# A change to a kernel

A Trainium2 kernel in raw Bass. Each change is traced through the code before it is run; then its result is given, and at the end why.

## The inputs

From the reference program:

~~~python
kernel_name = 'mk_adaln_d1_jaxref_r4_bd0e4c'
~~~

The reference program's inputs, by name, type and shape:

~~~text
L0_attn_hidden_states: float32 [4, 1024, 256]
L0_attn_Wq: float32 [256, 256]
L0_attn_Wk: float32 [256, 256]
L0_attn_Wv: float32 [256, 256]
L0_attn_Wg: float32 [256, 256]
L0_attn_Wo: float32 [256, 256]
L0_attn_lepe_w: float32 [256, 1, 5]
L0_attn_lepe_b: float32 [256]
L0_ffn_router_weight: float32 [32, 256]
L0_ffn_e_score_bias: float32 [32]
L0_ffn_gate_up_proj: float32 [32, 256, 256]
L0_ffn_down_proj: float32 [32, 256, 128]
L0_ffn_shared_gate_w: float32 [256, 256]
L0_ffn_shared_up_w: float32 [256, 256]
L0_ffn_shared_down_w: float32 [256, 256]
L0_c: float32 [4, 256]
L0_wmod: float32 [256, 1536]
~~~

## The kernel

This version passes the check below. Parts that the changes do not touch are left out, as marked.

~~~python
from contextlib import ExitStack
import numpy as np
import concourse.bass as bass
from concourse import mybir
F32 = mybir.dt.float32
I32 = mybir.dt.int32
U32 = mybir.dt.uint32
ALU = mybir.AluOpType
ACT = mybir.ActivationFunctionType
AX_X = mybir.AxisListType.X
PE, DVE, ACTE, SP = mybir.EngineType.PE, mybir.EngineType.DVE, mybir.EngineType.Activation, mybir.EngineType.SP
P = 128
B, S, D = 4, 1024, 256
H, DK = 8, 32
HW = DK // 2
C = D // P
HC = H // C
VW = P + 2
TILES = S // P
# ... lines 20 to 25 stand in the diff
TAPS = 5
PAD = TAPS // 2
E, I, TOPK = 32, 128, 6
WCOLS = C * 2 * I + D
# ... lines 30 to 37 left out
REGION = T + P
BLOCKS = T * TOPK // P + E
OUT_ROWS = TOPK * T
BUF = 8
# ... lines 42 to 48 stand in the diff
UNROLL = LAPS * BUF
DUO = 2
DUOS = BLOCKS // DUO
# ... lines 52 to 55 left out
PART = TPH
PARTS = NT // PART
# ... lines 58 to 68 stand in the diff
UNIT_LOADS = FIRST_UNIT * LAPS
def adaln_block_kernel(nc, x, w_q, w_k, w_v, w_g, w_o, lepe_w, lepe_b, w_router, e_bias, w_experts,
                       w_sg, w_su, w_sd, c_t, w_mod, rope_dim, consts, rank_consts, out):
    ctx = ExitStack()
    with ctx:
# ... lines 74 to 77 left out
        def sem(name):
            return ctx.enter_context(nc.semaphore(name))
        rows = nc.dram_tensor("expert_rows", ((E + 1) * REGION, ROW), F32, kind="Internal").ap()
        h2_cols = nc.dram_tensor("h2_cols", (PARTS - 2, P, C, HALF), F32, kind="Internal").ap()
        outs = nc.dram_tensor("expert_outs", (OUT_ROWS, D), F32, kind="Internal").ap()
        gate_rows = nc.dram_tensor("gate_rows", (1, B, 2, D), F32, kind="Internal").ap()
        ps_narrow = psum("ps_narrow", [P, 2, 512])
        ps_wide = psum("ps_wide", [P, 2, 2, 512])
        ps_kv = psum("ps_kv", [P, C, 512])
        x2 = sb("x2", [P, NT, D])
        mod_row = sb("mod_row", [P, B, 2, D])
        cst = sb("cst", [P, 2 * P + HC])
        ident = cst[:, 0:P]
        kv_mask = cst[:, P:2 * P]
        den_mask = cst[:, 2 * P:2 * P + HC]
        rcst = sb("rcst", [P, 2 * P + E + TILES + BLOCKS + 1])
        before = rcst[:, 0:P]
# ... lines 95 to 111 left out
        at = [0]
        def take(*shape, overlay=None, rows_=P):
            n = int(np.prod(shape))
            o = at[0] if overlay is None else overlay
            if overlay is None:
                at[0] += n
            assert o + n <= ARENA, (o, n)
            v = arena[0:rows_, o:o + n]
            if len(shape) == 2:
                v = v.rearrange("p (a b) -> p a b", a=shape[0])
            if len(shape) == 3:
                v = v.rearrange("p (a b c) -> p a b c", a=shape[0], b=shape[1])
            return v
        wall = take(E, WCOLS)
# ... lines 126 to 132 stand in the diff
        wv = take(C, D)
        wg = take(C, D)
        rdim = take(2, S)
        vt = take(C, S + 2 * PAD)
# ... lines 137 to 149 left out
        num = take(HALVES, C, HALF)
        gates4 = take(2, D, overlay=num_at, rows_=B)
        signs4 = take(2, D, overlay=num_at + 2 * D, rows_=B)
        qt = take(C, S)
        gt = take(C, S)
        lepe_at = at[0]
        lepe = take(C, S)
# ... lines 157 to 165 stand in the diff
        at[0] = max(at[0], wall_end)
        wr = take(C, E)
        mod_col = take(4 * C, B)
        h2t_at = at[0]
        h2t = take(C, S)
# ... lines 171 to 177 stand in the diff
        wmod = take(C, MOD, overlay=h2t_at)
        assert C * MOD <= C * S + TILES * D
# ... lines 180 to 194 left out
        mask, planes, not_first = (take(TILES, E) for _ in range(3))
        slot8 = take(TILES, 8)
        tok = take(TILES)
# ... lines 198 to 200 left out
        routing_end, at[0] = at[0], routing_at
# ... lines 202 to 204 left out
        at[0] = max(at[0], routing_end, blocks_end + C * HALF)
# ... lines 206 to 212 left out
        at[0] = max(at[0], ring_at + 2 * C * HALF)
# ... lines 214 to 230 left out
        mid = ([late[0], late[2]] + [take(C, HALF, overlay=h2_at + i * C * HALF) for i in range(2)]
               + [tail_in[1], take(C, HALF, overlay=h2_at)])
        rope_rows = take(2, TILES, HW, overlay=rope_at)
        moments = take(TPH, 6, overlay=rope_at + 2 * TILES * HW)
# ... lines 235 to 241 stand in the diff
        s_x_first, s_x_rest = [sem(f"s_x_first_in{hf}") for hf in range(HALVES)], sem("s_x_rest_in")
# ... lines 243 to 248 left out
        s_h2p = {i: sem(f"s_h2_part_in{i}") for i in range(PARTS) if i not in (2, 3)}
        s_out = sem("s_out_written")
        s_cond, s_mod_sums = sem("s_condition_silu"), sem("s_modulation_summed")
        s_gates, s_gates_out = sem("s_gates_bounded"), sem("s_gates_stored")
        s_mod_row, s_bcol = sem("s_mod_rows"), sem("s_mod_columns")
# ... lines 254 to 264 left out
        s_qk, s_qkread, s_vt, s_g = sem("s_qk_rotated"), sem("s_qk_read"), sem("s_vt_copied"), sem("s_g_copied")
# ... lines 266 to 275 stand in the diff
        s_x2 = sem("s_x2_added")
# ... lines 277 to 282 left out
        s_mask, s_rank, s_taken, s_slot = sem("s_chosen"), sem("s_ranked"), sem("s_ranks_taken"), sem("s_slots")
# ... lines 284 to 296 left out
        s_wgu = sem("s_block_weights_copied")
# ... lines 298 to 303 stand in the diff
        block = ctx.enter_context(nc.Block())
# ... lines 305 to 334 left out
        def _(sp):
            for hf in range(HALVES):
                sp.dma_start(x2[:, hf * TPH:(hf + 1) * TPH, :], x_v[0][:, hf * TPH:(hf + 1) * TPH, :]).then_inc(s_x_first[hf], 16)
            for dst, src in MOD_LOADS:
                sp.dma_start(dst, src).then_inc(s_w_mod, 16)
            for dst, src in PROJ_LOADS:
                sp.dma_start(dst, src).then_inc(s_w_proj, 16)
            for dst, src in GATE_LOADS:
                sp.dma_start(dst, src).then_inc(s_w_gates, 16)
            for dst, src in LOADS:
                sp.dma_start(dst, src).then_inc(s_w, 16)
            for b in range(1, B):
                sp.dma_start(x2[:, b * TILES:(b + 1) * TILES, :], x_v[b]).then_inc(s_x_rest, 16)
# ... lines 348 to 382 left out
            def write_padding(e):
                first = nc.values_load(pad_at[0:1, e:e + 1], engines=(SP,), min_val=0, max_val=E * REGION - P,
# ... lines 385 to 403 left out
            for b in range(B - 1):
                sp.wait_ge(s_scat[b], 16 * TILES * TOPK)
# ... lines 406 to 420 left out
            sp.wait_ge(s_scat[B - 1], 16 * TILES * TOPK)
# ... lines 422 to 428 left out
            for g in range(HALFWAY + 1, HALFWAY + 1 + BUF):
# ... lines 430 to 433 left out
                if g - HALFWAY - 1 < EARLY_IN:
# ... lines 435 to 456 stand in the diff
            last_out = nc.gpsimd.to_reg(OUT_ROWS - 1)
            def scatter_row(b, n):
                t, k = n // TOPK, n % TOPK
# ... lines 460 to 465 left out
            def wait_rows(b):
                pool.wait_ge(s_slot, b + 2)
                pool.wait_ge(s_hrow, 1 + (b + 1) * PAIRS)
            def scatter_through_round(b):
# ... lines 470 to 490 left out
                pool.wait_ge(s_gp, r * HALVES + 2)
# ... lines 492 to 508 stand in the diff
                pool.wait_ge(s_wo, r * HALVES + 2)
                scatter_rows(b, 46, TILES * TOPK)
# ... lines 511 to 554 left out
            for j in range(BLOCKS):
# ... lines 556 to 561 left out
                if j % EVERY == EVERY - 1 and n < TILES * TOPK:
# ... lines 563 to 569 stand in the diff
            def shared_silu(i):
                act.wait_ge(s_sg, i + 1)
                nc.scalar.activation(mid[i], ps_wide[:, 0], ACT.Silu).then_inc(s_sgs, 1)
            def norm_sums(norm, b, dump):
# ... lines 574 to 576 left out
                for t in range(TILES):
                    if norm == 1 and t % TPH == 0:
                        act.wait_ge(s_x2, b * HALVES + t // TPH + 1)
# ... lines 580 to 589 left out
                for t in range(TILES):
                    last = nc.scalar.activation(dump[:, t:t + 1, :], x2[:, b * TILES + t:b * TILES + t + 1, :], ACT.Square,
                                                bias=neg_mean[:, t:t + 1], accum_out=squares[:, t:t + 1])
# ... lines 593 to 600 left out
            def scaled(to, b, at_norm, done):
                for t in range(TILES):
                    col = slice(at_norm * TILES + t, at_norm * TILES + t + 1)
                    last = nc.scalar.activation(to[:, t:t + 1, :], x2[:, b * TILES + t:b * TILES + t + 1, :], ACT.Identity,
                                                bias=shifts[:, col], scale=rs_y[:, col])
# ... lines 606 to 615 left out
            for t in range(TPH):
                last = nc.scalar.activation(lepe_rows[:, t:t + 1, :], x2[:, t:t + 1, :], ACT.Square,
                                            bias=neg_means[:, t:t + 1], accum_out=sq[:, t:t + 1])
# ... lines 619 to 627 left out
            def body(b, front, back, follows):
                def copy_h1(b, p):
                    act.wait_ge(s_tr, b * PAIRS + p + 1)
                    for c in range(C):
                        last = nc.scalar.activation(h1t[:, c, p * 2 * P:(p + 1) * 2 * P],
                                                    ps_narrow[:, p % 2, c * 2 * P:(c + 1) * 2 * P], ACT.Identity,
                                                    bias=mod_col[:, c, b:b + 1], scale=mod_col[:, C + c, b:b + 1])
                    last.then_inc(s_h1, 1)
                def copy_v(hf):
                    act.wait_ge(s_kvt, b * HALVES + hf + 1)
                    nc.scalar.copy(v_sb[:, hf * TPH:(hf + 1) * TPH, :, 0:P],
                                   ps_kv[:].rearrange("p a (t c n) -> p (a t) c n", c=C, n=P)).then_inc(s_kvc, 1)
# ... lines 640 to 645 left out
                def copy_g(hf, slot):
                    act.wait_ge(s_gp, b * HALVES + hf + 1)
                    nc.scalar.copy(gt[:, :, hf * HALF:(hf + 1) * HALF], ps_wide[:, slot]).then_inc(s_g, 1)
                def copy_g_narrow():
                    act.wait_ge(s_gp, HALVES)
                    nc.scalar.copy(gt[:, :, HALF:S], ps_narrow[:]).then_inc(s_g, 1)
                if b == 0:
# ... lines 653 to 656 left out
                    nc.scalar.copy(rope_rows.rearrange("p i t n -> p (i t n)"), ps_kv[:, 0, 0:2 * TILES * HW]).then_inc(s_rope, 1)
# ... lines 658 to 665 left out
                def copy_h2(p):
# ... lines 667 to 670 left out
                    for c in range(C):
                        last = nc.scalar.activation(h2t[:, c, p * 2 * P:(p + 1) * 2 * P],
                                                    ps_narrow[:, p % 2, c * 2 * P:(c + 1) * 2 * P], ACT.Identity,
                                                    bias=mod_col[:, 2 * C + c, a:a + 1], scale=mod_col[:, 3 * C + c, a:a + 1])
# ... lines 675 to 678 left out
                def copy_rows(p):
                    if p == 0 and a >= 2:
                        act.wait_ge(s_scat[a - 2], 16 * TILES * TOPK)
# ... lines 682 to 693 stand in the diff
                if front:
# ... lines 695 to 701 left out
                if back:
                    second_norm(a)
                    if front:
                        copy_v(1)
                    else:
                        shared_silu(1)
# ... lines 708 to 718 stand in the diff
                if front and back:
                    copy_g(1, 1)
                if front and not back:
# ... lines 722 to 746 stand in the diff
                    copy_rows(3)
                if follows:
# ... lines 749 to 755 stand in the diff
            rounds(act, body)
            for i in range(2, BEFORE):
                shared_silu(i)
            def copy_rows_of(p):
                act.wait_ge(s_xbt, p + 1)
                nc.scalar.copy(xbt[:, p % 2, :], ps_narrow[:, p % 2]).then_inc(s_xbc, 1)
            def silu(p):
                if p < 2:
                    act.wait_ge(s_gu, p + 1)
                else:
                    act.wait_ge(s_y, p - 1)
# ... lines 767 to 774 left out
            def unit_silu(n):
                act.wait_ge(s_ug, n + 1)
                nc.scalar.activation(unit_mid, ps_kv[:, 0].rearrange("p (c n) -> p c n", c=C), ACT.Silu).then_inc(s_us, 1)
            act.wait_ge(s_slot, B + 1)
# ... lines 779 to 784 left out
            for p in range(DUOS):
                if p + 2 < DUOS:
                    act.wait_ge(s_xbt, p + 3)
                    copy_weights(p + 2)
                    copy_rows_of(p + 2)
# ... lines 790 to 803 stand in the diff
            pe.wait_ge(s_w_mod, WAIT_MOD)
# ... lines 805 to 817 left out
            def second_columns():
                for m in range(2 * C):
                    for c in range(C):
                        first = 3 * D + m * P
# ... lines 822 to 882 left out
            def body(b, front, back, follows):
# ... lines 884 to 904 left out
                def turn_rows(p):
                    if p == 1:
                        pe.wait_ge(s_lgm, b)
                    elif p == 2:
                        pe.wait_ge(s_hrow, 1 + a * PAIRS + 2)
                    elif p == 3 and front:
                        pe.wait_ge(s_taken, b + 1)
                    for i in range(2):
                        tok = slice((2 * p + i) * P, (2 * p + i + 1) * P)
                        for c in range(C):
                            last = nc.tensor.transpose(row_bank(p)[:, i * D + c * P:i * D + (c + 1) * P],
                                                       h2t[:, c, tok], ident)
                    last.then_inc(s_rowt, 1)
                def project_rows(w, lhs, hf, slot, done):
                    for i in range(TPH):
                        for c in range(C):
                            first = (hf * TPH + i) * P
# ... lines 922 to 949 left out
                def rank():
                    pe.wait_ge(s_mask, b)
# ... lines 952 to 967 stand in the diff
                    if p == 1:
                        pe.wait_ge(s_taken, b + 1)
                        if first:
                            pe.wait_ge(s_bcol, 2)
                    if p >= 2:
                        pe.wait_ge(s_h1, (b + 1) * PAIRS + p - 1)
                    turn(xhat, s_xhat, s_tr, (b + 1) * PAIRS, p)
                first = b == 0
# ... lines 976 to 1050 left out
                if not front:
                    for p in range(PAIRS):
                        turn_rows(p)
                    shared_down(1)
                    rank()
                    shared_up(2)
# ... lines 1057 to 1062 stand in the diff
                                      start=(t == 0), stop=(t == TILES - 1))
                    last.then_inc(s_kv, 1)
                    if back:
                        turn_rows(0)
                        turn_rows(1)
                    else:
                        second_columns()
                    pe.wait_ge(s_kvm, b + 1)
# ... lines 1071 to 1104 stand in the diff
                        turn_next(1)
                        if back:
                            turn_next(2)
# ... lines 1108 to 1133 left out
            def gate_up(p):
                pe.wait_ge(s_xbc, p + 1)
                bank = gate_up_bank(p)
                for i in range(DUO):
                    for half in range(2):
                        for c in range(C):
                            first = c * 2 * I + half * I
# ... lines 1141 to 1211 left out
            def sum_planes(n):
                if n >= 2:
                    pe.wait_ge(s_read, n - 1)
                shares = TAIL[n] in LAST
                pe.wait_ge(s_fin_pe[n], 16 * len(BY_PE[n]))
                for a in range(2):
                    for k in BY_PE[n]:
                        last = mm(summed[n % 2][:, a], ident, fin[n % FIN][k][:, 2 * a:2 * a + 2, :],
                                  start=(k == BY_PE[n][0]), stop=(k == BY_PE[n][-1] and not shares))
                if shares:
                    last = shared_down_onto(TAIL[n], summed[n % 2])
                last.then_inc(s_acc, 1)
            def shared_gate_up(i):
# ... lines 1225 to 1235 stand in the diff
            v = nc.vector
            linked = [0]
            def link(ins):
                ins.then_inc(s_link, 1)
                linked[0] += 1
                dve.wait_ge(s_link, linked[0])
            def alone():
                v.memset(spare_v[:], 0.0)
            def inverse_roots(lo, hi):
                both = slice(lo * TILES, hi * TILES)
                var, y, tmp = rs_v[:, both], rs_y[:, both], rs_t[:, both]
                link(v.tensor_scalar(var, sq[:, both], 1.0 / D, EPS, ALU.mult, ALU.add))
                link(v.tensor_scalar(y.bitcast(I32), var.bitcast(I32), -0.5, RSQRT_SEED, ALU.mult, ALU.add))
                for _ in range(3):
                    link(v.tensor_tensor(tmp, y, y, ALU.mult))
# ... lines 1251 to 1257 stand in the diff
            v.memset(not_first[:, :, 0:1], 0.0)
            v.memset(score[:, :, E:E + 2], SENTINEL).then_inc(s_slot, 1)
            v.memset(vt[:, :, 0:PAD], 0.0).then_inc(s_taken, 1)
            v.memset(vt[:, :, PAD + S:PAD + S + PAD], 0.0)
# ... lines 1262 to 1281 left out
            v.tensor_scalar(mod_col[:, C:2 * C, :], ps_narrow[:, 0, C * B:2 * C * B].rearrange("p (m b) -> p m b", b=B),
                            1.0, None, ALU.add).then_inc(s_bcol, 1)
            def bound_gates():
# ... lines 1285 to 1289 left out
                v.scalar_tensor_tensor(gates4, signs4, -1.0, gates4, ALU.add, ALU.mult).then_inc(s_gates, 1)
            def second_columns():
# ... lines 1292 to 1294 left out
                v.tensor_scalar(mod_col[:, 3 * C:4 * C, :], sums[:, C:2 * C], 1.0, None, ALU.add).then_inc(s_bcol, 1)
            def gate_of(n):
                return mod_row[:, n * PART // TILES, 1:2, :].to_broadcast([P, PART, D])
            def shared_mid(i):
                dve.wait_ge(s_sgs, i + 1)
                dve.wait_ge(s_su, i + 1)
                v.tensor_tensor(mid[i], mid[i], ps_wide[:, 1], ALU.mult).then_inc(s_sm, 1)
            def shared_add(i):
                dve.wait_ge(s_sd, i + 1)
                by_tile = ps_kv[:].rearrange("p a (t d) -> p (a t) d", d=D)
                part = x2[:, ORDER[i] * PART:(ORDER[i] + 1) * PART, :]
                link(v.tensor_tensor(by_tile, by_tile, gate_of(ORDER[i]), ALU.mult))
                v.tensor_tensor(part, part, by_tile, ALU.add).then_inc(s_sx, 1)
            def body(b, front, back, follows):
                a = b - 1
                def rotate_rows(hf, slot, n):
                    tiles = slice(hf * TPH, (hf + 1) * TPH)
# ... lines 1312 to 1372 left out
                def take_ranks():
                    dve.wait_ge(s_rank, b)
                    v.tensor_tensor(comb, ps_narrow[:, 1, 0:TILES * E].rearrange("p (t e) -> p t e", e=E),
                                    base1[:, None, :].to_broadcast(wide), ALU.add).then_inc(s_taken, 1)
                    dve.wait_ge(s_taken, b + 1)
                    link(v.tensor_tensor(comb, comb, mask, ALU.mult))
                def slots():
                    if a >= 2:
                        dve.wait_ge(s_scat[a - 2], 16 * TILES * TOPK)
                    slot_i = slots_i[a % 2]
                    v.tensor_copy(seen[:, 0, :], seen[:, TILES, :])
                    for t in range(TILES):
                        last = v.max(slot8[:, t, :], comb[:, t, :])
                    link(last)
                    v.tensor_scalar(slot_i[:, :, 0:TOPK], slot8[:, :, 0:TOPK], -1.0, None, ALU.add)
                    link(v.tensor_tensor(comb, prob, mask, ALU.mult))
                    link(v.tensor_reduce(psm, comb, AX_X, ALU.add))
                def rows_of_slots():
# ... lines 1391 to 1399 left out
                    v.tensor_scalar(tok, tok, float(S), None, ALU.add).then_inc(s_slot, 1)
                def convolve(taps):
                    for j in taps:
                        for c in range(C):
                            last = v.scalar_tensor_tensor(lepe[:, c], vt[:, c, j:j + S], lw[:, c, j:j + 1], lepe[:, c],
                                                          ALU.mult, ALU.add)
                        if j < TAPS - 1:
                            link(last)
# ... lines 1408 to 1436 stand in the diff
                if first:
# ... lines 1438 to 1443 left out
                    v.tensor_scalar(pad_row[:, D:ROW].rearrange("p (e n) -> p e n", n=2).bitcast(U32)[:, :, 1],
                                    pad_no.to_broadcast([P, E]), float(OUT_ROWS - T), None, ALU.add).then_inc(s_pad_row, 1)
# ... lines 1446 to 1449 left out
                    convolve(range(1, 2))
                    rotate(1, 1, 3, False)
                    rotate(1, 0, 4, True)
                    mask_kv()
# ... lines 1454 to 1464 stand in the diff
                    dve.wait_ge(s_squares[1], b)
                    if follows:
# ... lines 1467 to 1470 left out
                    convolve(range(1, 2))
                    rotate(1, 1, 3, True)
                    rotate(1, 0, 4, False)
# ... lines 1474 to 1483 stand in the diff
                    dve.wait_ge(s_squares[1], b)
# ... lines 1485 to 1491 left out
                    shared_mid(2)
                    slots()
                    rows_of_slots()
                if front:
# ... lines 1496 to 1501 stand in the diff
                        count_blocks(0, ps_narrow[:, 1])
# ... lines 1503 to 1505 left out
            def count_blocks(late_half, ps):
                dve.wait_ge(s_cnt, late_half + 1)
                ei = ecol_i[:, 2 * late_half:2 * late_half + 2]
                if late_half:
                    v.tensor_scalar(put_f[:], block_no[0:1, 0:UNROLL], -1.0, float(FULL + UNROLL - 1), ALU.mult, ALU.add)
                    link(v.tensor_tensor(pad_f[:], ps[0:1, E:2 * E], base1[0:1, :], ALU.add))
                    v.tensor_scalar(pad_at[:], pad_f[:], -1.0, None, ALU.add).then_inc(s_table, 1)
                link(v.tensor_scalar(ei[:, 0:1], ps[0:E, 0:1], float(P - 1 if late_half else 0), None, ALU.add))
                link(v.tensor_scalar(ei[:, 1:2], ei[:, 0:1], P.bit_length() - 1, None, ALU.arith_shift_right))
                if late_half:
                    link(v.tensor_copy(ecol[:, 3:4], ei[:, 1:2]))
                    v.tensor_tensor(ecol[:, 4:5], ecol[:, 3:4], ecol[:, 2:3], ALU.subtract).then_inc(s_nb, 1)
# ... lines 1518 to 1536 left out
            def make_table(late_half, ps):
                dve.wait_ge(s_find, late_half + 1)
                tab_f, to = tab_of[late_half], slice(late_half * FULL, (late_half + 1) * FULL)
# ... lines 1540 to 1561 left out
            def weigh(p):
                dve.wait_ge(s_y, p + 1)
# ... lines 1564 to 1569 left out
            def unit_multiply(n):
                dve.wait_ge(s_uu, n + 1)
                v.tensor_tensor(unit_mid, unit_mid, ps_kv[:, 0].rearrange("p (c n) -> p c n", c=C), ALU.mult).then_inc(s_um, 1)
            def unit_add(n):
# ... lines 1574 to 1577 left out
                part = x2[:, first_tile:first_tile + UNIT, :]
                link(v.tensor_tensor(by_tile, by_tile, gate_of(ORDER[i])[:, 0:UNIT, :], ALU.mult))
                v.tensor_tensor(part, part, by_tile, ALU.add).then_inc(s_ux, 1)
# ... lines 1581 to 1587 left out
            for p in range(DUOS):
# ... lines 1589 to 1600 left out
                if at == DUOS_OF - 1 and p < 3 * DUOS_OF:
                    (count_blocks, compare_blocks, make_table)[p // DUOS_OF](1, ps_kv[:, 0])
# ... lines 1603 to 1611 stand in the diff
                part = x2[:, ORDER[TAIL[n]] * PART:(ORDER[TAIL[n]] + 1) * PART, :]
                dve.wait_ge(s_acc, n + 1)
# ... lines 1614 to 1628 stand in the diff
    def get(name):
        return np.asarray(inputs[name])
    def columns(w):
        return np.ascontiguousarray(w.T.reshape(-1, P, w.shape[0]).transpose(1, 0, 2))
# ... lines 1633 to 1678 left out
~~~

## The check

Each version is built for the chip and then run in the instruction-level simulator with its race detector on. The run must end, and the outputs must be finite and agree with the reference within bounds. A version can fail by a data race, a semaphore race, a deadlock, NaN or inf, wrong values, a read of memory that it has not written, or a refusal by the build. The simulator fills memory that was never written with NaN and refuses most reads of bytes that still belong to an earlier tile.

## Change 1, to the kernel above

~~~diff
--- before.py
+++ after.py
@@ -20,6 +20,8 @@
 HALF = 512
 HALVES = S // HALF
 TPH = HALF // P
+KW = P + HC
+WIDE = TPH - 1
 PAIRS = TILES // 2
 T = B * S
 NT = T // P
@@ -42,7 +44,7 @@
 ROUNDS = BLOCKS // BUF
 FIN = 4
 AHEAD = 16
-BY_PE = [[3, 4, 5] if n in (3, 5, 7) else [4, 5] for n in range(8)]
+BY_PE = [[4, 5] if n in (0, 4) else [3, 4, 5] for n in range(8)]
 BY_DVE = [[k for k in range(TOPK) if k not in by_pe] for by_pe in BY_PE]
 EVERY = 3
 LAPS = 2
@@ -58,11 +60,14 @@
 ORDER = [0, 1, PARTS - 2, PARTS - 1] + list(range(2, PARTS - 2))
 BEFORE = 5
 LAST, AMONG = [BEFORE], [BEFORE + 1, BEFORE + 2]
-TAIL = [0, 1, 2, LAST[0], 3, 4] + AMONG
+TAIL = [0, 1, 2, 3, LAST[0], 4] + AMONG
 UNIT = PART // 2
 UNITS = [(i, n) for i in AMONG for n in range(PART // UNIT)]
 assert sorted(TAIL) == list(range(PARTS))
 CLEAR = FIN - 1
+UNDER = (E - 1) * WCOLS // (PART * D) - CLEAR * TOPK
+LATEST = 2
+MIDDLE = 3
 FULL = (T - S) * TOPK // P - E
 assert FULL == BLOCKS // 2 and FULL % UNROLL == 0
 FIRST_UNIT = FULL // UNROLL - len(UNITS)
@@ -126,7 +131,7 @@
         wall_end = at[0]
         at[0] = 0
         fin = [[take(PART, D) for _ in range(TOPK)] for _ in range(FIN)]
-        assert at[0] <= wall_end and CLEAR * PART * TOPK * D <= (E - 1) * WCOLS
+        assert at[0] <= wall_end and 0 < UNDER < TOPK
         at[0] = 0
         wq = take(C, D)
         wk = take(C, D)
@@ -157,9 +162,10 @@
         lepe_rows = take(TILES, D, overlay=lepe_at)
         vsum_h = take(C, HALVES)
         vsum = take(C)
-        kvm = take(C, P)
-        ksm = take(C, HC)
-        rden = take(TILES * H)
+        vneg = take(C)
+        kvk = take(C, KW)
+        vrows = take(C, P)
+        rden = take(TILES, C, HC)
         wo_g = take(C, D)
         h1_at = at[0]
         h1t = take(C, S)
@@ -171,7 +177,7 @@
         yb_first = take(BUF, D, overlay=h2t_at)
         h2_at = at[0]
         h2 = take(TILES, D)
-        rden_x = take(TILES, D, overlay=h2_at)
+        attended = take(TILES, D, overlay=h2_at)
         wgu = take(4, DOWN, overlay=h2_at)
         hrow_at = at[0]
         hrow_odd = take(TILES, ROW)
@@ -235,7 +241,6 @@
         mean_var = take(TPH, 2, overlay=rope_at + 2 * TILES * HW + TPH * 6)
         slots_i = [sb(f"slot_i{n}", [P, TILES, TOPK], U32) for n in range(2)]
         spare_v, spare_a = sb("spare_v", [P, 1]), sb("spare_a", [P, 4])
-        s_spare = sem("s_spare_zeroed")
         meta = sb("meta", [P, METAS, 2])
         meta_i = meta[:].bitcast(U32)
         s_w_mod, s_w_proj, s_w = sem("s_modulation_in"), sem("s_projections_in"), sem("s_weights_in")
@@ -266,10 +271,8 @@
         s_vsum = sem("s_v_summed")
         s_kv = sem("s_kv_summed")
         s_kvm = sem("s_kv_masked")
-        s_den, s_rden = sem("s_den_summed"), sem("s_rden")
-        s_rdx = sem("s_rden_spread")
-        s_num, s_numc = sem("s_num_summed"), sem("s_num_copied")
-        s_rdb = sem("s_rden_broadcast")
+        s_num, s_att = sem("s_num_and_den_summed"), sem("s_attended_rows")
+        s_attt, s_vrow = sem("s_attended_turned"), sem("s_mean_v_in_rows")
         s_o = sem("s_o_gated")
         s_wo = sem("s_o_projected")
         s_wg = sem("s_wo_gated")
@@ -298,6 +301,7 @@
         s_y, s_yc = sem("s_down"), sem("s_down_weighted")
         s_put = [sem(f"s_outputs_put{i}") for i in range(UNROLL)]
         s_fin = [sem(f"s_outputs_in{i}") for i in range(PARTS)]
+        s_fin_end = sem("s_latest_outputs_in")
         s_fin_pe = [sem(f"s_outputs_in_for_tensor{i}") for i in range(PARTS)]
         s_acc, s_read, s_res = sem("s_planes_summed"), sem("s_planes_read"), sem("s_result")
         summed = [ps_narrow, ps_kv]
@@ -435,22 +439,34 @@
                     load_h2(LAST[g - HALFWAY - 1])
             for g in range(HALFWAY + 1 + BUF, ROUNDS - 1):
                 load_blocks(g, False)
-            def load_planes(n):
-                if n >= FIN:
-                    sp.wait_ge(s_res, n - FIN + 1)
+            def load_plane(n, k):
                 first = ORDER[TAIL[n]] * PART * P
-                for k in BY_PE[n] + BY_DVE[n]:
-                    sp.dma_start(fin[n % FIN][k], outs[k * T + first:k * T + first + PART * P, :].rearrange(
-                        "(p t) d -> p t d", p=P)).then_inc(s_fin_pe[n] if k in BY_PE[n] else s_fin[n], 16)
+                landed = s_fin_pe[n] if k in BY_PE[n] else s_fin_end if (n, k) == (PARTS - 1, LATEST) else s_fin[n]
+                sp.dma_start(fin[n % FIN][k], outs[k * T + first:k * T + first + PART * P, :].rearrange(
+                    "(p t) d -> p t d", p=P)).then_inc(landed, 16)
+            def wait_read(n, k):
+                if k in BY_PE[n]:
+                    sp.wait_ge(s_acc, n + 1)
+                elif k:
+                    sp.wait_ge(s_read, n + 1)
+                else:
+                    sp.wait_ge(s_res, n + 1)
             for u in range(UNROLL):
                 sp.wait_ge(s_put[u], written[u])
             for n in range(CLEAR):
-                load_planes(n)
+                for k in BY_PE[n] + BY_DVE[n]:
+                    load_plane(n, k)
+            for k in range(UNDER):
+                load_plane(CLEAR, k)
+            sp.wait_ge(s_y, DUOS)
+            for k in range(UNDER, TOPK):
+                load_plane(CLEAR, k)
+            for n in range(FIN, PARTS):
+                for k in BY_PE[n] + [k for k in (3, 1, 0, LATEST) if k not in BY_PE[n]]:
+                    wait_read(n - FIN, k)
+                    load_plane(n, k)
             for u in range(UNROLL):
                 sp.wait_ge(s_put[u], 16 * ROUNDS // LAPS)
-            sp.wait_ge(s_y, DUOS)
-            for n in range(CLEAR, PARTS):
-                load_planes(n)
         @block.gpsimd
         def _(pool):
             last_row = nc.gpsimd.to_reg(E * REGION - 1)
@@ -492,17 +508,17 @@
                 scatter_rows(b, 25, 28)
                 pool.wait_ge(s_kv, r + 1)
                 scatter_rows(b, 28, 30)
-                pool.wait_ge(s_num, r * HALVES * C + 1)
+                pool.wait_ge(s_num, r * HALVES + 1)
                 scatter_rows(b, 30, 32)
-                pool.wait_ge(s_num, r * HALVES * C + 3)
+                pool.wait_ge(s_num, r * HALVES + 2)
                 scatter_rows(b, 32, 34)
                 pool.wait_ge(s_rank, r)
                 scatter_rows(b, 34, 36)
                 pool.wait_ge(s_rowt, r * PAIRS)
                 scatter_rows(b, 36, 39)
-                pool.wait_ge(s_rdb, r * HALVES + 1)
+                pool.wait_ge(s_attt, r * HALVES + 1)
                 scatter_rows(b, 39, 41)
-                pool.wait_ge(s_rdb, r * HALVES + 2)
+                pool.wait_ge(s_attt, r * HALVES + 2)
                 scatter_rows(b, 41, 44)
                 pool.wait_ge(s_wo, r * HALVES + 1)
                 scatter_rows(b, 44, 46)
@@ -563,7 +579,7 @@
                     scatter_row(B - 1, n)
         @block.scalar
         def _(act):
-            act.wait_ge(s_spare, 1)
+            act.wait_ge(s_slot, 1)
             nc.scalar.activation(spare_a[:, 1:2], spare_a[:, 3:4], ACT.Silu)
             def alone(n):
                 nc.scalar.copy(spare_a[:, n:n + 1], spare_a[:, 3:4])
@@ -682,12 +698,6 @@
                     act.wait_ge(s_rowt, a * PAIRS + p + 1)
                     nc.scalar.copy(hrows[a % 2][:, 2 * p:2 * p + 2, 0:D],
                                    row_bank(p).rearrange("p (t d) -> p t d", d=D)).then_inc(s_hrow, 1)
-                def copy_num(hf):
-                    for m in range(C):
-                        act.wait_ge(s_num, (b * HALVES + hf) * C + m + 1)
-                        src = ps_kv[:, m] if hf else ps_wide[:, 1, m]
-                        last = nc.scalar.activation(num[:, hf, m], src, ACT.Identity, bias=vsum[:, m:m + 1])
-                    last.then_inc(s_numc, 1)
                 if back:
                     act.wait_ge(s_squares[0], min(b + 2, B))
                     norm_sums(1, a, h2)
@@ -708,11 +718,6 @@
                 if follows and not back:
                     act.wait_ge(s_x_rest, 16 * (B - 1))
                     norm_sums(0, 1, hrow_even[:, :, 0:D])
-                def expand(hf):
-                    act.wait_ge(s_rden, b + 1)
-                    heads = slice(hf * TPH * H, (hf + 1) * TPH * H)
-                    nc.scalar.copy(rden_x[:, hf * TPH:(hf + 1) * TPH, :].rearrange("p t (h n) -> p (t h) n", n=DK),
-                                   rden[:, heads, None].to_broadcast([P, TPH * H, DK])).then_inc(s_rdx, 1)
                 if back:
                     for p in range(PAIRS):
                         copy_h2(p)
@@ -722,25 +727,14 @@
                     copy_v(1)
                     act.wait_ge(s_squares[0], 2)
                     norm_sums(0, 2, hrow_even[:, :, 0:D])
-                    act.wait_ge(s_mod_row, 16)
-                    act.wait_ge(s_vsum, 1)
-                    copy_num(0)
                 if back:
                     exponentials()
                     copy_rows(0)
                     copy_rows(1)
                 if follows:
                     first_norm(b + 1)
-                if front and back:
-                    act.wait_ge(s_vsum, b + 1)
-                    copy_num(0)
-                if front:
-                    expand(0)
-                    expand(1)
                 if back:
                     copy_rows(2)
-                if front:
-                    copy_num(1)
                 if front and not back:
                     copy_g_narrow()
                 if back:
@@ -749,7 +743,7 @@
                     copy_h1(b + 1, 0)
                     copy_h1(b + 1, 1)
                     if back and b + 2 < B:
-                        act.wait_ge(s_rdb, (b + 1) * HALVES)
+                        act.wait_ge(s_attt, (b + 1) * HALVES)
                         norm_sums(0, b + 2, h2)
                     copy_h1(b + 1, 2)
                     copy_h1(b + 1, 3)
@@ -790,14 +784,16 @@
                 silu(p)
                 if unit_at(p) is not None and p % DUOS_OF == 1:
                     unit_silu(unit_at(p))
-            def put_out(n):
-                act.wait_ge(s_res, n + 1)
-                tiles = slice(ORDER[TAIL[n]] * PART, (ORDER[TAIL[n]] + 1) * PART)
+            def put_out(n, at, end, results):
+                act.wait_ge(s_res, results)
+                tiles = slice(ORDER[TAIL[n]] * PART + at, ORDER[TAIL[n]] * PART + end)
                 act.dma_start(out_v[:, tiles, :], x2[:, tiles, :]).then_inc(s_out, 16)
             shared_silu(LAST[0])
-            for n in range(PARTS):
-                put_out(n)
-            act.wait_ge(s_out, 16 * PARTS)
+            for n in range(PARTS - 1):
+                put_out(n, 0, PART, n + 1)
+            put_out(PARTS - 1, 0, PART // 2, PARTS)
+            put_out(PARTS - 1, PART // 2, PART, PARTS + 1)
+            act.wait_ge(s_out, 16 * (PARTS + 1))
         @block.tensor
         def _(pe):
             mm = nc.tensor.matmul
@@ -952,16 +948,20 @@
                     pe.wait_ge(s_hrow, 1 + a * PAIRS + (1 if front else PAIRS))
                     mm(ps_narrow[:, 1, 0:TILES * E], before, mask, start=True, stop=False)
                     mm(ps_narrow[:, 1, 0:TILES * E], ones, seen[:, 0:TILES, :], start=False, stop=True).then_inc(s_rank, 1)
-                def numerator(hf, m):
-                    mm(ps_kv[:, m] if hf else ps_wide[:, 1, m], kvm[:, m, :], qt[:, m, hf * HALF:(hf + 1) * HALF],
-                       start=True, stop=True).then_inc(s_num, 1)
-                def broadcast(hf):
-                    pe.wait_ge(s_rdx, b * HALVES + hf + 1)
+                def numerators(hf):
                     for i in range(TPH):
-                        for m in range(C):
-                            last = nc.tensor.transpose(ps_wide[:, hf, m, i * P:(i + 1) * P],
-                                                       rden_x[:, hf * TPH + i, m * P:(m + 1) * P], ident)
-                    last.then_inc(s_rdb, 1)
+                        tok = slice((hf * TPH + i) * P, (hf * TPH + i + 1) * P)
+                        for c in range(C):
+                            to = ps_wide[:, hf, c, i * KW:(i + 1) * KW] if i < WIDE else ps_kv[:, hf, c * KW:(c + 1) * KW]
+                            last = mm(to, qt[:, c, tok], kvk[:, c, :], start=True, stop=True)
+                    last.then_inc(s_num, 1)
+                def turn_attended(hf):
+                    pe.wait_ge(s_att, b * HALVES + hf + 1)
+                    for i in range(TPH):
+                        for c in range(C):
+                            last = nc.tensor.transpose(ps_wide[:, hf, c, i * P:(i + 1) * P],
+                                                       attended[:, hf * TPH + i, c * P:(c + 1) * P], ident)
+                    last.then_inc(s_attt, 1)
                 def turn_next(p):
                     if p < 2 and back:
                         pe.wait_ge(s_hrow, 1 + a * PAIRS + 3 + p)
@@ -1057,6 +1057,10 @@
                 if front:
                     pe.wait_ge(s_kvc, (b + 1) * HALVES)
                     pe.wait_ge(s_qk, 3 if first else b * 4 + 4)
+                    pe.wait_ge(s_vsum, b + 1)
+                    for c in range(C):
+                        last = mm(ps_kv[:, c, 2 * P:3 * P], vneg[:, c:c + 1].to_broadcast([P, P]), ident, start=True, stop=True)
+                    last.then_inc(s_vrow, 1)
                     for c in range(C):
                         for t in range(TILES):
                             last = mm(ps_kv[:, c, 0:P + 1], k_sb[:, t, c * P:(c + 1) * P], v_sb[:, t, c, 0:P + 1],
@@ -1071,34 +1075,25 @@
                     if first:
                         pe.wait_ge(s_qk, 4)
                     pe.wait_ge(s_g, 1 if first else b * HALVES + HALVES)
-                    for t in range(TILES):
-                        if t in (0, 2, 4):
-                            numerator(t // TPH, t // 2 % C)
-                        for c in range(C):
-                            last = mm(ps_wide[:, 0, 0, t * H + c * HC:t * H + (c + 1) * HC], qt[:, c, t * P:(t + 1) * P],
-                                      ksm[:, c, :], start=True, stop=True)
-                    last.then_inc(s_den, 1)
-                    if back:
-                        rank()
-                        turn_rows(2)
-                    numerator(1, 1)
-                    broadcast(0)
+                    numerators(0)
+                    numerators(1)
                     if first:
-                        pe.wait_ge(s_numc, 1)
-                        broadcast(1)
                         pe.wait_ge(s_bcol, 2)
                         for m in range(C):
                             for c in range(C):
                                 last = mm(ps_narrow[:, m], wg[:, c, m * P:(m + 1) * P], h1t[:, c, HALF:S],
                                           start=(c == 0), stop=(c == C - 1))
                         last.then_inc(s_gp, 1)
+                    else:
+                        rank()
+                        turn_rows(2)
+                    turn_attended(0)
+                    if back and follows:
+                        turn_next(0)
+                    turn_attended(1)
                     if back:
                         turn_rows(3)
-                        pe.wait_ge(s_numc, b * HALVES + 1)
-                        broadcast(1)
-                        if follows:
-                            turn_next(0)
-                    if first:
+                    else:
                         pe.wait_ge(s_g, HALVES)
                         turn_next(0)
                     if follows:
@@ -1225,11 +1220,12 @@
                 shared_gate(i)
                 shared_up(i)
             pe.wait_ge(s_xbc, DUOS)
-            sum_planes(0)
             pe.wait_ge(s_hm, DUOS)
+            for n in range(MIDDLE):
+                sum_planes(n)
             pe.wait_ge(s_yc, BLOCKS)
             shared_gate_up(LAST[0])
-            for n in range(1, PARTS):
+            for n in range(MIDDLE, PARTS):
                 sum_planes(n)
         @block.vector
         def _(dve):
@@ -1251,7 +1247,7 @@
                     link(v.scalar_tensor_tensor(tmp, tmp, -0.5, var, ALU.mult, ALU.mult))
                     link(v.scalar_tensor_tensor(y, tmp, 1.5, y, ALU.add, ALU.mult))
                 v.tensor_tensor(shifts[:, both], neg_means[:, both], y, ALU.mult).then_inc(s_rs, 1)
-            v.memset(spare_a[:], 0.0).then_inc(s_spare, 1)
+            v.memset(spare_a[:], 0.0)
             link(v.memset(pad_row[:], 0.0))
             v.memset(seen[:, 0, :], 0.0)
             link(v.memset(not_first, 1.0))
@@ -1408,29 +1404,47 @@
                         else:
                             last.then_inc(s_conv, 1)
                 def mask_kv():
+                    dve.wait_ge(s_vrow, b + 1)
+                    v.tensor_tensor(vrows, ps_kv[:, :, 2 * P:3 * P], kv_mask[:, None, :].to_broadcast([P, C, P]), ALU.mult)
                     dve.wait_ge(s_kv, b + 1)
                     for c in range(C):
-                        v.tensor_tensor(kvm[:, c], ps_kv[:, c, 0:P], kv_mask, ALU.mult)
-                        last = v.tensor_scalar(ksm[:, c], den_mask, ps_kv[:, c, P:P + 1], None, ALU.mult)
+                        v.tensor_scalar(kvk[:, c, P:KW], den_mask, ps_kv[:, c, P:P + 1], None, ALU.mult)
+                    for c in range(C):
+                        link(v.tensor_tensor(kvk[:, c, 0:P], ps_kv[:, c, 0:P], kv_mask, ALU.mult))
+                        last = v.scalar_tensor_tensor(kvk[:, c, 0:P], vrows[:, c], ps_kv[:, c, P:P + 1], kvk[:, c, 0:P],
+                                                      ALU.mult, ALU.add)
                     last.then_inc(s_kvm, 1)
-                def invert_den():
-                    dve.wait_ge(s_den, b + 1)
-                    link(v.tensor_scalar(rden, ps_wide[:, 0, 0, 0:TILES * H], float(S), None, ALU.add))
-                    v.reciprocal(rden, rden).then_inc(s_rden, 1)
+                def attend(hf):
+                    dve.wait_ge(s_num, b * HALVES + hf + 1)
+                    first_t, last_t = hf * TPH, hf * TPH + WIDE
+                    in_wide = ps_wide[:, hf, :, 0:WIDE * KW].rearrange("p c (t n) -> p c t n", n=KW)
+                    in_kv = ps_kv[:, hf, 0:C * KW].rearrange("p (c n) -> p c n", n=KW)
+                    v.tensor_scalar(rden[:, first_t:last_t].rearrange("p t c h -> p c t h"), in_wide[:, :, :, P:KW],
+                                    float(S), None, ALU.add)
+                    link(v.tensor_scalar(rden[:, last_t], in_kv[:, :, P:KW], float(S), None, ALU.add))
+                    link(v.reciprocal(rden[:, first_t:last_t + 1], rden[:, first_t:last_t + 1]))
+                    for c in range(C):
+                        v.tensor_tensor(attended[:, first_t:last_t, c * P:(c + 1) * P].rearrange("p t (h n) -> p t h n", n=DK),
+                                        in_wide[:, c, :, 0:P].rearrange("p t (h n) -> p t h n", n=DK),
+                                        rden[:, first_t:last_t, c, :, None].to_broadcast([P, WIDE, HC, DK]), ALU.mult)
+                    v.tensor_tensor(attended[:, last_t].rearrange("p (c h n) -> p c h n", c=C, n=DK),
+                                    in_kv[:, :, 0:P].rearrange("p c (h n) -> p c h n", n=DK),
+                                    rden[:, last_t, :, :, None].to_broadcast([P, C, HC, DK]), ALU.mult).then_inc(s_att, 1)
                 def close_o(hf):
-                    dve.wait_ge(s_numc, b * HALVES + hf + 1)
-                    dve.wait_ge(s_rdb, b * HALVES + hf + 1)
-                    link(v.tensor_tensor(num[:, hf], num[:, hf], ps_wide[:, hf], ALU.mult))
+                    dve.wait_ge(s_attt, b * HALVES + hf + 1)
                     if hf == 0:
                         dve.wait_ge(s_conv, b + 1)
-                    link(v.tensor_tensor(num[:, hf], num[:, hf], lepe[:, :, hf * HALF:(hf + 1) * HALF], ALU.add))
+                    for c in range(C):
+                        link(v.scalar_tensor_tensor(num[:, hf, c], ps_wide[:, hf, c], vneg[:, c:c + 1],
+                                                    lepe[:, c, hf * HALF:(hf + 1) * HALF], ALU.subtract, ALU.add))
                     dve.wait_ge(s_g, b * HALVES + hf + 1)
                     v.tensor_tensor(num[:, hf], num[:, hf], gt[:, :, hf * HALF:(hf + 1) * HALF], ALU.mult).then_inc(s_o, 1)
                 def gate_projection():
                     v.tensor_tensor(wo_g, wo, mod_row[:, b:b + 1, 0, :].to_broadcast([P, C, D]), ALU.mult).then_inc(s_wg, 1)
                 def sum_v():
                     dve.wait_ge(s_tap, b + 1)
-                    v.tensor_tensor(vsum, vsum_h[:, :, 0], vsum_h[:, :, 1], ALU.add).then_inc(s_vsum, 1)
+                    link(v.tensor_tensor(vsum, vsum_h[:, :, 0], vsum_h[:, :, 1], ALU.add))
+                    v.tensor_scalar(vneg, vsum, -1.0 / S, None, ALU.mult).then_inc(s_vsum, 1)
                 wide = [P, TILES, E]
                 first = b == 0
                 hurry, tabled = front and back, front and back and not follows
@@ -1454,11 +1468,11 @@
                     dve.wait_ge(s_squares[0], 2)
                     inverse_roots(0, 1)
                     second_columns()
-                    convolve(range(2, 3))
+                    attend(0)
+                    attend(1)
+                    convolve(range(2, TAPS))
                     dve.wait_ge(s_mod_row, 16)
                     gate_projection()
-                    invert_den()
-                    convolve(range(3, TAPS))
                 elif hurry:
                     rotate(0, 0, 1, True)
                     rotate(0, 1, 2, False)
@@ -1474,10 +1488,10 @@
                     convolve(range(2, 4))
                     softmax()
                     choose()
+                    attend(0)
+                    attend(1)
+                    take_ranks()
                     convolve(range(4, TAPS))
-                    invert_den()
-                    take_ranks()
-                    slots()
                 else:
                     shared_mid(0)
                     make_table(0, ps_narrow[:, 1])
@@ -1496,6 +1510,7 @@
                     close_o(0)
                     close_o(1)
                     if hurry:
+                        slots()
                         rows_of_slots()
                     add_o(0)
                     if tabled:
@@ -1603,9 +1618,10 @@
             weigh(DUOS - 2)
             weigh(DUOS - 1)
             def add_planes(n):
-                dve.wait_ge(s_fin[n], 16 * len(BY_DVE[n]))
+                planes = [k for k in BY_DVE[n] if (n, k) != (PARTS - 1, LATEST)]
+                dve.wait_ge(s_fin[n], 16 * len(planes))
                 f = fin[n % FIN]
-                for k in BY_DVE[n][1:]:
+                for k in planes[1:]:
                     link(v.tensor_tensor(f[0], f[0], f[k], ALU.add))
             def close(n):
                 f = fin[n % FIN]
@@ -1614,15 +1630,28 @@
                 v.tensor_tensor(f[0], f[0], summed[n % 2][:].rearrange("p a (t d) -> p (a t) d", d=D), ALU.add).then_inc(s_read, 1)
                 dve.wait_ge(s_read, n + 1)
                 link(v.tensor_tensor(f[0], f[0], gate_of(ORDER[TAIL[n]]), ALU.mult))
-                v.tensor_tensor(part, part, f[0], ALU.add).then_inc(s_res, 1)
-            add_planes(0)
-            close(0)
-            add_planes(1)
-            shared_mid(LAST[0])
-            close(1)
-            for n in range(2, PARTS):
+                last = v.tensor_tensor(part, part, f[0], ALU.add)
+                if n < PARTS - 1:
+                    last.then_inc(s_res, 1)
+                else:
+                    link(last)
+            def close_latest():
+                n, half = PARTS - 1, PART // 2
+                f = fin[n % FIN][LATEST]
+                first = ORDER[TAIL[n]] * PART
+                dve.wait_ge(s_fin_end, 16)
+                for at in (0, half):
+                    link(v.tensor_tensor(f[:, at:at + half], f[:, at:at + half], gate_of(ORDER[TAIL[n]])[:, 0:half], ALU.mult))
+                    part = x2[:, first + at:first + at + half, :]
+                    v.tensor_tensor(part, part, f[:, at:at + half], ALU.add).then_inc(s_res, 1)
+            for n in range(MIDDLE):
                 add_planes(n)
                 close(n)
+            shared_mid(LAST[0])
+            for n in range(MIDDLE, PARTS):
+                add_planes(n)
+                close(n)
+            close_latest()
 def kernel(**inputs):
     import concourse.bacc as bacc
     from concourse.bass_utils import run_bass_kernel_spmd
~~~

### Trace

1. The hunks in order.
- Constants: `KW=P+HC`=132, `WIDE`=3, new `BY_PE`, `TAIL`, `UNDER`, `LATEST`=2, `MIDDLE`=3.
- Arena: `kvm`, `ksm` become `vneg`, `kvk`, `vrows`; `rden` is reshaped; `attended` overlays `h2_at`.
- Semaphores: `s_spare`, `s_den`, `s_rden`, `s_rdx`, `s_numc`, `s_rdb` go; `s_att`, `s_attt`, `s_vrow`, `s_fin_end` arrive.
- SP: planes are loaded one by one with `wait_read`.
- GpSimd: its waits follow the new counts.
- ScalarE: `copy_num` and `expand` go; `put_out` is split for the last part.
- TensorE: `numerators`, `turn_attended`, a matmul of `vneg` into `ps_kv[:, c, 256:384]`, and a new order of `rank`, `turn_rows` and `turn_next`.
- VectorE: `mask_kv`, `attend`, `close_o`, `sum_v`, `add_planes`, `close_latest`.

2. Is the new algebra right? With m = vsum/S, `kvk` holds kv − m·ksum. `attended` is q·(kv − m·ksum)/(q·ksum + S). `close_o` subtracts `vneg` = −m, which adds m and gives (q·kv + vsum)/(q·ksum + S). This is the old quotient. The matmul `vneg[...].to_broadcast([P, P])` against `ident` yields vneg[n] on every row, as `vrows` needs. The values agree.

3. Do the PSUM shapes fit? `ps_wide[:, hf, c, i*132:...]` for i=0,1,2 ends at 396 of 512. The fourth tile goes to `ps_kv[:, hf, 0:264]`. Each output stays in one bank. `attend(0)` reads `ps_wide[:, 0]` and `ps_kv[:, 0]` while `numerators(1)` writes `ps_wide[:, 1]` and `ps_kv[:, 1]`: disjoint banks. `turn_attended(hf)` waits for `s_att`, incremented by the last read of those banks. That pair closes.

4. Does the row matmul lose its data when the kv group starts? The kv group starts with `start=(t == 0)` in the same bank. The Trainium skill's PSUM page says that starting a group clears bits and not data, so columns 256:384 keep their values. The kv sum writes 0:129. The value is intact.

5. Who touches `ps_kv` around `s_vrow`? TensorE: `last.then_inc(s_vrow, 1)`, then at once, with no wait printed between, `mm(ps_kv[:, c, 0:P + 1], ...)` for c=0,1 and t=0..7, then `s_kv`. VectorE: `dve.wait_ge(s_vrow, b + 1)`, then `v.tensor_tensor(vrows, ps_kv[:, :, 2 * P:3 * P], ...)`, and only afterwards `dve.wait_ge(s_kv, b + 1)`. For b=0 the read needs `s_vrow`=1 and the kv matmuls need nothing more. The read covers banks c=0 and c=1, all 128 partitions; the 16 matmuls write both banks, all four quadrants. Columns 256:384 and 0:129 do not overlap, so there is no byte conflict.

6. Does something else order that read against those writes? The previous wait on TensorE is `s_qk` at 3 for b=0, and `b*4+4` later. In the later rounds the last rotation precedes `mask_kv`; where it is called there is left out, so whether it follows at once or nearly so, with VectorE about to wait for `s_vrow` when TensorE runs, is open. The read may start while the first of 16 fp32 matmuls is under way. The following `s_kv` wait holds later VectorE instructions, not this one. No line makes TensorE wait until `vrows` is written; `s_kvm` is waited on only after the kv group. The PSUM page states that two engines on one bank and quadrant at once collide even at disjoint columns. This pair stays open in every round b=0..3.

7. Could the old code have had the same pair? Its `mask_kv` read `ps_kv` only after `s_kv`, and its numerators used separate banks from the reads beside them. The early read is new.

8. Is `vneg` safe to rewrite? `sum_v` links `vsum` and then increments `s_vsum` on `vneg`; TensorE waits for it. The next round's write follows VectorE's own `s_vrow` wait of this round, after the matmul's read. `kvk` is next rewritten after `attend` saw `s_num`. Both close. Where `sum_v` is called is left out.

9. Can the new order deadlock? In a middle round TensorE issues both numerators, then `rank()` needs `s_mask`, given by `choose()` before `attend(0)`. `turn_attended(0)` needs `attend(0)`. `turn_next(0)` needs `s_hrow` 1+4a+3, given by `copy_rows(2)` after `turn_rows(2)`, already issued. `turn_attended(1)` follows. `turn_rows(3)` needs `s_taken`, given by `take_ranks()` after `attend(1)`. No cycle is visible.

10. Is `attended` safe over `h2`? It is written after `s_num`; ScalarE reuses `h2` as a dump after `s_attt` reaches (b+1)*2, when TensorE has read all of it. This closes for the dump.

11. Tail: `UNDER` = 31*768//1024 − 18 = 23 − 18 = 5, so the assertion holds, and 23 planes need 23552 of 23808 columns. The sixth waits for `s_y`. For n=4, k=4,5 wait for `s_acc` 1, k=3,1,2 for `s_read` 1, k=0 for `s_res` 1; all readers of the slot have then passed. For n=7, plane 2 signals `s_fin_end` alone, and `s_fin[7]` expects the two others, 32. `s_res` reaches PARTS+1 by the two halves, matching both `put_out` waits.

12. The outs reads now precede the full `s_put` wait. They rest on `written[u]`, whose definition is left out, and the first three parts already relied on it. No finding rests there.

13. `s_spare` is replaced by `s_slot` 1, incremented by a later VectorE memset than the one of `spare_a`; VectorE is strict FIFO. It holds.

14. Weighing: algebra, counts and tail agree. The open place is the read of `ps_kv[:, :, 256:384]` beside the kv accumulation in the same two banks. If the detector counts banks, as the check describes, it reports a bank conflict in the first round or a later one, ahead of any output comparison. If it looked at bytes only, the version would likely pass. The forecast is a race by PSUM bank.

Verdict before the run: it fails with a data race (chance of passing: 40 in 100).

### Result

The version failed with a data race.

~~~text
PsumBankConflict: PSUM bank conflict (core 0): DVE READ(ps_kv) and the earlier PE WRITE(ps_kv) both use PSUM bank 6, partitions 0-31, and nothing orders them: the earlier instruction is PE instruction #106 and engine DVE is only synchronized with PE instructions through #98.
Prior Instruction I-6303 :  PE Matmult out=[dt.float32@ps_kv_set:[[1024, 128], [1, 129]]] in=[dt.float32@arena_set+10020:[[40544, 128], [1, 129]], dt.float32@arena_set+7944:[[40544, 128], [1, 128]]] start_tensor_calc=False stop_tensor_calc=True tile_size=(128, 128) tile_position=(0, 0) 
Current Instruction I-11825 : DVE TensorTensor wait:S[s_mean_v_in_rows]>=1 out=[dt.float32@arena_set+21332:[[40544, 128], [1, 256]]] in=[dt.float32@ps_kv_set+256:[[1024, 128], [512, 2], [1, 128]], dt.float32@cst_set+128:[[260, 128], [0, 2], [1, 128]]] op=AluOpType.mult 
~~~

## Trying a fix

Step 6 found it: the DVE read at `ps_kv_set+256`, waiting only for `s_mean_v_in_rows`, meets PE's kv write of 129 columns in bank 6. The signal predates that write. A repair needs the read after `s_kv`, where `s_kvm` already keeps PE off both banks.

~~~diff
--- before.py
+++ after.py
@@ -1406,6 +1406,6 @@
                 def mask_kv():
                     dve.wait_ge(s_vrow, b + 1)
+                    dve.wait_ge(s_kv, b + 1)
                     v.tensor_tensor(vrows, ps_kv[:, :, 2 * P:3 * P], kv_mask[:, None, :].to_broadcast([P, C, P]), ALU.mult)
-                    dve.wait_ge(s_kv, b + 1)
                     for c in range(C):
                         v.tensor_scalar(kvk[:, c, P:KW], den_mask, ps_kv[:, c, P:P + 1], None, ALU.mult)
~~~

`s_kv` follows every kv matmul, and later writes of `ps_kv` follow `s_kvm`, so the read is fenced on both sides. TensorE needs nothing from VectorE between them, so no new cycle arises. The kv start leaves columns 256:384 intact. No count or space changes. What weighs against is a hidden second fault: `sum_planes(1)` now precedes the `s_yc` wait, and the banks of the last downs are left out. Chance of passing: 72 in 100.

The patched version passed the check.

The run confirms the swap against the simulator; the patched version was not run on a chip. The patch cures the fault and gives up overlapping the `vrows` multiply with the kv sum. So the try's "A repair needs the read after `s_kv`" is too strict: holding the kv group until the read is done would also order the pair, though whether VectorE can reach `mask_kv` before that group in every round rests on left-out lines. "later writes of `ps_kv` follow `s_kvm`" guesses at left-out `row_bank` and `second_columns`. The `sum_planes(1)` risk did not show.

## Why change 1 failed

The deciding rule is on the Trainium skill's PSUM page: two engines in one bank and quadrant need an order, whatever the columns.

Before the change, `mask_kv` waited for `s_kv` ahead of its reads of `ps_kv`, and that wait protected them. The change put a read of `ps_kv` behind `s_vrow` alone, which TensorE signals before the kv matmuls into the same banks.

The fault could also occur on a chip: by that page, an overlap raises `PSUM_COLLISION` (status 1004) and the read mostly returns wrong data. Chip timing was not run.

The trace in hindsight. The forecast was right. Steps 5 and 6 decided it.

Step 6 has a false detail: "The previous wait on TensorE is `s_qk` at 3 for b=0". The nearest earlier wait is `pe.wait_ge(s_vsum, b + 1)`. It precedes the `vneg` matmul and does not order the read either, so the finding stands. Step 6's "or nearly so" about later rounds is a guess, and the message names only one pair.

Step 12 leans on the left-out `written[u]`; step 8 leaves the place of `sum_v` open. Step 14 has a false detail, "as the check describes": the check speaks of a data race and does not mention banks. The result settles the doubt of step 14: for two engines in PSUM the detector counts banks, by quadrant, not bytes. The trace named no second fault, and the patched version passed with the one pair mended.

To carry over. When a small result is parked in spare columns of a PSUM bank that a following accumulation also uses, check that the other engine's read is ordered, before or after, against each matmul of that accumulation that writes the same bank and quadrant; disjoint columns do not separate them.
